# A change to a kernel

A Trainium2 kernel in raw Bass. Each change is traced through the code before it is run; then its result is given, and at the end why.

## The inputs

From the reference program:

~~~python
kernel_name = 'mk_rec_standalone_d1_rec_r8_85f9b7'
~~~

The reference program's inputs, by name, type and shape:

~~~text
r_sequence_ids: int32 [2048, 200]
r_retrieved_indices: int32 [2048, 50]
L0_rec_item_embeddings: float32 [12500, 512]
L0_rec_W_rec: float32 [512, 512]
L0_rec_b_rec: float32 [512]
L0_rec_gate_W: float32 [512, 1024]
L0_rec_gate_b: float32 [512]
L0_rec_proj_W: float32 [12500, 512]
L0_rec_proj_b: float32 [12500]
~~~

## The kernel

This version passes the check below. Parts that the changes do not touch are left out, as marked.

~~~python
import itertools
from collections import deque
from contextlib import ExitStack
import concourse.bass as bass
from concourse import mybir
F32 = mybir.dt.float32
F16 = mybir.dt.float16
BF16 = mybir.dt.bfloat16
I32 = mybir.dt.int32
I16 = mybir.dt.int16
U8 = mybir.dt.uint8
ALU = mybir.AluOpType
ACT = mybir.ActivationFunctionType
AX = mybir.AxisListType
P = 128
G = 512
KH = 4
H = 512
QUAD = 4
UNIT = 8
RING = 6
STAGE = 3
CVT = 3
SLOT = 2
GROUPS = 7
LANES = 2
LANE = 4
SUMMED = 4
NORM = 14
NORM_CHUNKS = 7
ROWS = 4
ROW_SLOTS = 3
BANKS = 5
COUNT_BANKS = 3
BOTH = (P - 1) * 65537
F16_TOP = 14
EXP_BIAS = 127
USER, TURN, GATE = range(3)
FIRST_TURN = [(kind, m) for kind in (TURN, USER, GATE) for m in range(KH)]
FIRST_USER = [(kind, m) for kind in (USER, TURN, GATE) for m in range(KH)]
ORDER = {0: FIRST_TURN, 1: FIRST_USER, 2: FIRST_USER, 3: FIRST_USER}
PASS = {
    0: dict(pool=10, pieces=(6, 7, 8, 9, 12, 13, 14, 15, 21, 22, 23, 24), square=16, sum=17, high=19, low=19, diff=20,
            mix=26, fsum=28, flow=29),
    1: dict(pool=34, pieces=(36, 36, 37, 37, 39, 39, 40, 40, 46, 46, None, None), square=41, sum=42, high=43, low=43,
            diff=44),
}
LOGITS = {
    1: dict(pieces=(None,) * 10 + (0, 0), mix=0, fsum=3, flow=4),
    2: dict(pool=109, pieces=(112, 114, 116, 118, 130, 131, 132, 133, 145, 147, 149, 151), square=134, sum=137, high=138,
            low=141, diff=142, mix=153, fsum=158, flow=160),
    3: dict(pool=173, pieces=(176, 178, 180, 182, 236, 237, 238, 239, 250, 252, 254, 256), square=241, sum=243, high=245,
            low=247, diff=249, mix=257, fsum=263, flow=265),
}
WEIGHTS = dict(sum=1, high=(3, 3, 4), low=(3, 3, 4))
STRIPS = dict(square=(34, 36), sum=(36, 38), high=(38, 41), low=(41, 44))
ADDS_PASS = (0, 28, 56, 114)
ADDS_END = 225
ALONE = 17
USERS_AT, USERS_STEPS = 270, 12
SUMS_AT = (296, 320)
class Plan:
    def __init__(self, seq_len, top_k, users, items, hidden):
        self.seq_len, self.top_k = seq_len, top_k
        self.users, self.items, self.hidden = users, items, hidden
        self.low_seq = seq_len - P
        self.chunks = -(-items // P)
        self.pairs = self.chunks // 2
        self.groups = users // G
        self.blocks = users // P
        self.quads = G // QUAD
        self.units = G // UNIT
        self.width = next(n for n in range(512, 0, -1) if items % n == 0)
        self.strips = items // self.width
        self.rounds = top_k // SLOT
        self.copies = 32
        assert self.chunks == 2 * self.pairs == NORM * NORM_CHUNKS and hidden == H
        assert self.groups == 4 and self.rounds * SLOT == top_k
        assert self.items + self.copies - 1 <= self.chunks * P
        self.place_batches()
    def quads_by(self, i, half=1):
        return max(0, min(self.quads, (2 * i + half - 5) * self.quads // 90))
    def units_by(self, i):
        return min(self.units, self.quads_by(i + 1) // 2 + 1)
    def place_batches(self):
        self.batches = [(b, r) for b in range(SUMMED, self.blocks) for r in range(self.rounds)]
        self.adds = [(b, r) for b, r in self.batches if r > 0]
        self.last_add = {b: k for k, (b, r) in enumerate(self.adds) if r == self.rounds - 1}
        self.group_of, self.freed_by, self.landed, self.mid_until = {}, {}, {}, 0
        lane = LANE // SLOT
        free = deque((group, None) for group in range(LANES * lane, GROUPS))
        free += [(group, ("lane", 1)) for group in range(lane, LANES * lane)]
        free.append((GROUPS, ("low",)))
        late = deque()
        uses = [0] * (GROUPS + 4)
        done = 0
        for batch in self.batches:
            while not free:
                b, r = self.adds[done]
                group = self.group_of[b, r]
                if group == GROUPS and done >= ADDS_PASS[3]:
                    self.mid_until = done + 1
                else:
                    free.append((group, ("add", done)))
                if done == ADDS_PASS[2] - 1:
                    free += [(group, ("lane", SUMMED - 1)) for group in range(lane)]
                if done == ADDS_PASS[3]:
                    free += [(GROUPS + 1 + a, ("cvt",)) for a in range(3)]
                if late and done >= late[0][0]:
                    free.append(late.popleft()[1])
                if r == self.rounds - 1:
                    late.append((done + 2, (self.group_of[b, 0], ("ret", b))))
                done += 1
            group, event = free.popleft()
            self.group_of[batch], self.freed_by[batch] = group, event
            uses[group] += 1
            self.landed[batch] = uses[group]
        assert self.mid_until > 0
def pooling_program(nc, pl, ids, ret_ids, emb, w_rec_t, b_rec, w_gate_t, b_gate, proj_t, proj_b,
                    emb_parts, pool_dram, ret_dram, out):
    NQ, NP, NG, NB, K = pl.chunks, pl.pairs, pl.groups, pl.blocks, pl.top_k
    NS, W = pl.strips, pl.width
    GROUP_BLOCKS = G // P
    LOADS = [(c, (0, 1)) for c in range(NS)] + [(c, (2,)) for c in range(ALONE)]
    LOADS += [(c, (3,)) for c in range(ALONE)]
    TURNS = len(LOADS)
    STEPS = [(t, g, b) for g in range(2) for t in range(2) for b in range(GROUP_BLOCKS)]
    STEPS += [(t, g, b) for t in range(2, TURNS) for g in LOADS[t][1] for b in range(GROUP_BLOCKS)]
    LAST = len(STEPS)
    PAIRS = (NS - ALONE) // 2
    FOURS = 4 * PAIRS
    B11, B21, B22, T1, T2, T4, T3 = range(7)
    def begun(t):
        return min(n for n, step in enumerate(STEPS) if step[0] == t)
    def ended(t):
        return 1 + max(n for n, step in enumerate(STEPS) if step[0] <= t)
    strip_steps = {"square": {9: 2}, "sum": {10: 2}, "high": {12: 2}, "low": {12: 2}}
    for t in range(3, TURNS):
        if t < NS:
            strip_steps["square"][begun(t - 1)] = t
            strip_steps["sum"][begun(t - 1) + 2] = t
        wide = len(LOADS[t - 1][1]) > 1
        strip_steps["high"][begun(t - 1) + (3 if wide else 0)] = t
        strip_steps["low"][begun(t - 1) + (4 if wide else 1)] = t
    low_at = {t: n for n, t in strip_steps["low"].items()}
    with ExitStack() as scope:
        def sem(name):
            return scope.enter_context(nc.semaphore(name))
        def sb(name, shape, dt):
            return scope.enter_context(nc.sbuf_tensor(name, shape, dt))
        counts = sb("counts", [P, 2 * NQ * G], U8)
        ring = sb("ring", [P, RING * 2 * 2 * H], F16)
        mid = sb("mid", [P, STAGE * 4096 + CVT * 2048], U8)
        keys = sb("keys", [P, 12288 + 2 * 8 * NQ * 2 * 2], U8)
        row_hots_t = sb("row_hots", [P, 2 * 8 * P * 2], F16)
        gathered = sb("gathered", [P, GROUPS * SLOT, H], F32)
        ret_rows = sb("ret_rows", [P, NB * K], I32)
        recip = sb("recip", [P, G], F32)
        pair_columns = sb("pair_columns", [P, P, 2], F16)
        ones_h = sb("ones_h", [P, P], F16)
        ones_f = sb("ones_f", [P, P], F32)
# ... lines 162 to 171 left out
        weight_sq = sb("weight_sq", [P, 4], F32)
        strip_sq = sb("strip_sq", [P, NS], F32)
        strip_scale = sb("strip_scale", [P, NS], F32)
        strip_unscale = sb("strip_unscale", [P, NS], F32)
        out_scale = sb("out_scale", [P, 2, 2], F32)
        def part_of(tile, at, bytes_, dt):
            return tile[:, at:at + bytes_].bitcast(dt)
        def heads(squares):
            return squares.bitcast(BF16).rearrange("p (n h) -> p n h", h=2)[:, :, 1]
# ... lines 181 to 229 left out
        SW = KH * W
# ... lines 231 to 248 left out
        banks_ps = scope.enter_context(nc.psum_tensor("banks_ps", [P, KH + COUNT_BANKS + 1, 512], F32))
# ... lines 250 to 269 left out
        def logit_bank(n):
            return (n + KH) % BANKS
# ... lines 272 to 358 left out
        def pair_source(i):
            if i in (B11, B21, B22):
                return pair_raw[:, i // B22, (0, 2, 2)[i]:(2, 4, 4)[i]]
            return pair_raw[:, 1, 0:2] if i == T3 else pair_sums[:, i - T1]
        def pair_factor(p, i):
            plain = 1 if i in (B11, B21, T4) else 0
            return pair_scale[:, p, plain:plain + 1]
        def four_of(q):
            return q // 4, 2 + q % 4 // 2, q % 2
        def product_bank(i):
            return banks_ps[:, i - 1, 0:W]
        def four_moved(q, n):
            return LAST + 4 * q + n
        def wait_pair(eng, p):
            g, i = divmod(p, NP)
            if i == NP - 1:
                eng.wait_ge(pooled_done, KH * (g + 1))
            else:
                eng.wait_ge(pair_pooled, g * (NP - 1) + i + 1)
        def staged(i):
            if STAGE <= i < 2 * STAGE:
                return early_stage[:, i - STAGE]
            return stage[:, i % STAGE]
        def staged_in(i):
            if STAGE <= i < 2 * STAGE:
                return early_in[i - STAGE], 16
            return stage_in[i % STAGE], 16 * (1 if i < STAGE else i // STAGE)
        def ring_loads(p):
            return sum(1 for q in range(NP, p + 1) if q % RING == p % RING)
        def wait_ret_stored(eng, block):
            if block < SUMMED:
                eng.wait_ge(lane_stored[block], 16)
            else:
                eng.wait_ge(ret_stored[block % 2], 16 * ((block - SUMMED) // 2 + 1))
        def lane_landed(block, a):
            turns = 1 if block < LANES else block - LANES + 2
            return 16 * turns * len(range(a, K, LANE))
        def adds_by_pass(g, i):
            if g <= 0:
                return 0
            return ADDS_PASS[g - 1] + min(ADDS_PASS[g] - ADDS_PASS[g - 1], (i + 1) * (ADDS_PASS[g] - ADDS_PASS[g - 1]) // 47)
        def products(places, at):
            cost = {USER: 3 * KH, TURN: KH, GATE: 6 * KH}
            return sum(cost[ORDER[g][piece][0]] for g, place in places.items() for piece in range(12)
                       if "pieces" in place and place["pieces"][piece] == at)
        pass_work = list(itertools.accumulate(16 + products(PASS, i) for i in range(NP)))
        block_work = list(itertools.accumulate(3 * KH + products(LOGITS, n) if n > LOGITS[1]["flow"] else 0
                                               for n in range(ADDS_END + 1)))
        def adds_in_last(i):
            first, last = ADDS_PASS[NG - 2:NG]
            return first + (last - first) * pass_work[i] // pass_work[-1]
        def adds_by_block(n):
            first, last = ADDS_PASS[NG - 1], len(pl.adds)
            return first if n < 0 else first + (last - first) * block_work[min(n, ADDS_END)] // block_work[-1]
        parts = emb_parts.rearrange("p (c t h) -> p c t h", t=2, h=H)
        table = emb.rearrange("p (c h) -> p c h", h=H)
# ... lines 415 to 417 left out
        def _(sp):
            def load_ids(g):
                if g > 0:
                    sp.wait_ge(ids_ready, g)
                sp.dma_start(raw, ids[:, g]).then_inc(ids_in, 16)
            def load_stage(i):
                sp.dma_start(staged(i), table[:, 2 * i:2 * i + 2]).then_inc(staged_in(i)[0], 16)
            def store_parts(i):
                sp.wait_ge(low_made, i + 1)
                sp.dma_start(parts[:, 2 * i:2 * i + 2], ring_v[:, i % RING]).then_inc(ring_stored[i % RING], 16)
            def load_parts(p):
                i = p % NP
                wait_pair(sp, p - RING)
                if p - RING < NP:
                    sp.wait_ge(ring_stored[p % RING], 16 * ((p - RING) // RING + 1))
                sp.wait_ge(ring_stored[i % RING], 16 * (i // RING + 1))
                sp.dma_start(ring_v[:, p % RING], parts[:, 2 * i:2 * i + 2]).then_inc(ring_in[p % RING], 16)
            def store_pool(g):
                sp.wait_ge(pooled_moved, KH * (g + 1))
                sp.dma_start(pool_dram[g], pool_out).then_inc(pool_stored, 16)
            def load_pool(g):
                sp.wait_ge(pool_stored, 16 * (g + 1))
                if g > 0:
                    sp.wait_ge(fused_low, g)
                else:
                    sp.wait_ge(weight_low, 3)
                sp.dma_start(pool_t, pool_dram[g]).then_inc(pool_in, 16)
            def load_strip(t):
                c = LOADS[t][0]
                if t >= 2:
                    sp.wait_ge(strip_low, t - 1)
                sp.dma_start(strip[:, t % 2], proj[:, :, c * W:(c + 1) * W]).then_inc(strip_in[t % 2], 16)
            def load_bias(t):
                c = LOADS[t][0]
                if t >= 2:
                    sp.wait_ge(logits_moved, ended(t - 2))
                sp.dma_start(bias[:, t % 2], proj_b.rearrange("(a n) -> a n", a=1)[:, c * W:(c + 1) * W]
                             .broadcast_to((P, W))).then_inc(bias_in[t % 2], 16)
            def load_pair(p):
                if p == 0:
                    sp.wait_ge(dense_made, 12 * NG)
                    sp.wait_ge(fused_low, NG)
                else:
                    sp.wait_ge(pair_low, 7 * p)
                for s in range(2):
                    c = ALONE + 2 * p + s
                    sp.dma_start(pair_raw[:, s], proj[:, :, c * W:(c + 1) * W]).then_inc(pair_raw_in, 16)
            def load_pair_bias(p):
                c = ALONE + 2 * p
                if p >= 2:
                    sp.wait_ge(logits_moved, four_moved(4 * (p - 1), 0))
                sp.dma_start(pair_bias[:, p % 2].rearrange("p s w -> p (s w)"),
                             proj_b.rearrange("(a n) -> a n", a=1)[:, c * W:(c + 2) * W].broadcast_to((P, 2 * W)))\
                    .then_inc(pair_bias_in[p % 2], 16)
            load_ids(0)
            sp.dma_start(ret_rows[:], ret_ids).then_inc(ret_ids_in, 16)
            sp.dma_start(b_rec_t[:], b_rec).then_inc(biases_in, 16)
            sp.dma_start(b_gate_t[:], b_gate).then_inc(biases_in, 16)
            for n in range(NORM):
                if n >= 3:
                    sp.wait_ge(norm_squared, n - 2)
                if n == 8:
                    load_ids(1)
                sp.dma_start(norm_stage[:, n % 3], emb[:, n * NORM_CHUNKS * H:(n + 1) * NORM_CHUNKS * H])\
                    .then_inc(norm_in[n % 3], 16)
            for i in range(2 * STAGE):
                load_stage(i)
            for i in range(NP):
                store_parts(i)
                if i < STAGE:
                    load_stage(i + 2 * STAGE)
                elif i >= 2 * STAGE and i + STAGE < NP:
                    load_stage(i + STAGE)
                if i == 17:
                    load_ids(2)
            for g in range(1, NG):
                for i in range(NP):
                    load_parts(g * NP + i)
                    if i == 12:
                        store_pool(g - 1)
                    if i == 20 and g == 1:
                        load_ids(3)
                    if g == NG - 2:
                        if i == 38:
                            sp.wait_ge(cvt_made, g * NP + 32)
                            sp.dma_start(raw_gate, w_gate_t.rearrange("(k p) n -> p k n", p=P)).then_inc(gate_in, 16)
                        if i == 46:
                            sp.wait_ge(cvt_made, g * NP + 40)
                            sp.dma_start(raw_rec, w_rec_t.rearrange("(k p) n -> p k n", p=P)).then_inc(rec_in, 16)
                    if g == NG - 1:
                        if i == 10:
                            load_pool(0)
                        if i == 35:
                            load_pool(1)
                        if i == 34:
                            sp.wait_ge(cvt_made, (NG - 1) * NP + strip_pairs)
                            load_strip(0)
                            load_strip(1)
            sp.wait_ge(cvt_made, (NG - 1) * NP + bias_pairs)
            load_bias(0)
            store_pool(NG - 1)
            for t in range(TURNS):
                if t + 2 < TURNS:
                    load_strip(t + 2)
                if t == 4:
                    load_pool(2)
                if t == 20:
                    load_pool(3)
                if t + 1 < TURNS:
                    load_bias(t + 1)
                if t == NS + ALONE + 4:
                    load_pair(0)
                    load_pair_bias(0)
                    load_pair_bias(1)
                if t == NS + ALONE + 12:
                    load_pair(1)
            for p in range(2, PAIRS):
                load_pair(p)
                load_pair_bias(p)
        @block0.gpsimd
        def _(pool):
            source = emb.rearrange("p (c h) -> (p c) h", h=H)
            def column(block, n):
                return bass.IndirectOffsetOnAxis(ret_rows[:, block * K + n:block * K + n + 1], 0)
            def gather_batch(block, r):
                group = pl.group_of[block, r]
                event = pl.freed_by[block, r]
                if event is not None:
                    kind = event[0]
                    if kind == "low":
                        pool.wait_ge(low_made, NP)
                    elif kind == "cvt":
                        pool.wait_ge(cvt_made, NG * NP)
                    elif kind in ("ret", "lane"):
                        wait_ret_stored(pool, event[1])
                    else:
                        pool.wait_ge(added, event[1] + 1)
                for a in range(SLOT):
                    pool.indirect_dma_start(slots[group][:, a], None, source, column(block, r * SLOT + a))\
                        .then_inc(gather_in[group], 16)
            def store_ret(block):
                pool.wait_ge(ret_made, block - SUMMED + 1)
                pool.dma_start(ret_dram[:, block], slots[pl.group_of[block, 0]][:, 0]).then_inc(ret_stored[block % 2], 16)
            def store_lane(block):
                pool.wait_ge(lane_made, block + 1)
                pool.dma_start(ret_dram[:, block], gathered[:, block % LANES * LANE if block < LANES else 0])\
                    .then_inc(lane_stored[block], 16)
            def gather_lane(block, turn):
                lane = block if block < LANES else 0
                for n in range(turn * LANE, min(turn * LANE + LANE, K)):
                    a = n % LANE
                    to, landed = gathered[:, lane * LANE + a], sum_in[lane][a]
                    if turn == 0:
                        pool.indirect_dma_start(to, None, source, column(block, n)).then_inc(landed, 16)
                    else:
                        pool.wait_ge(landed, lane_landed(block, a) - 16 * len(range(a, K, LANE)) + 16 * turn)
                        pool.indirect_dma_start(to, None, source, column(block, n), compute_op=ALU.add).then_inc(landed, 16)
            pool.iota(columns_i, [[1, P]], base=0, channel_multiplier=0)
            pool.iota(last_row_i, [[0, 1]], base=0, channel_multiplier=1)
            pool.memset(ones_h[:], 1.0)
            pool.memset(ones_f[:], 1.0)
            pool.memset(identity[:], 1.0)
            pool.drain().then_inc(columns_made, 1)
            pool.affine_select(out=identity[:], in_=identity[:], pattern=[[-1, P]], compare_op=ALU.is_equal,
                               fill=0.0, base=0, channel_multiplier=1)
            pool.drain().then_inc(consts_made, 1)
            pool.wait_ge(ret_rows_made, 1)
            turns = -(-K // LANE)
            for turn in range(turns):
                if 0 < turn < 7:
                    pool.wait_ge(hots_made, 9 * turn)
                elif turn >= 7:
                    pool.wait_ge(high_made, 4 + 6 * (turn - 7))
                for block in range(LANES):
                    gather_lane(block, turn)
            pool.wait_ge(ret_rows_made, 2)
            def load_ret(g):
                assert stored >= 4 * g + 4
                for block in range(4 * g, 4 * g + 4):
                    wait_ret_stored(pool, block)
                if g == 0:
                    pool.wait_ge(quad_counted, NG * pl.quads)
                else:
                    pool.wait_ge(gate_used, g)
                pool.dma_start(ret_raw, ret_dram[:, 4 * g:4 * g + 4]).then_inc(raw_in, 16)
            stored = SUMMED
            for index, (block, r) in enumerate(pl.batches):
                if index == 3:
                    store_lane(0)
                    store_lane(1)
                for turn in range(turns):
                    if index == 3 + 2 * turn:
                        if turn == 0:
                            wait_ret_stored(pool, 0)
                        gather_lane(2, turn)
                    if index == 33 + 3 * turn // 2:
                        if turn == 0:
                            wait_ret_stored(pool, 2)
                        gather_lane(3, turn)
                if index == 32:
                    store_lane(2)
                if index == 60:
                    store_lane(3)
                if index == 61:
                    load_ret(0)
                if index == 110:
                    load_ret(1)
                if index == 212:
                    load_ret(2)
                event = pl.freed_by[block, r]
                if event is not None and event[0] == "add":
                    while stored < NB and event[1] > pl.last_add[stored]:
                        store_ret(stored)
                        stored += 1
                gather_batch(block, r)
# ... lines 633 to 660 left out
        def _(dve):
# ... lines 662 to 678 left out
            def make_hots(n):
                u = n % pl.units
                if n >= 2:
                    dve.wait_ge(quad_counted, 2 * (n - 1))
                rk = row_key[:, u * 16:u * 16 + 16].rearrange("p (k a v) -> p k a v", a=1, v=2)
                ck = chunk_key[:, u * 16:u * 16 + 16].rearrange("p (k a v) -> p k a v", a=1, v=2)
                cols = pair_columns[:].rearrange("p (a c) v -> p a c v", a=1)
                dve.tensor_tensor(row_hots[:, n % 2], cols.broadcast_to((P, 8, P, 2)),
                                  rk.broadcast_to((P, 8, P, 2)), ALU.is_equal)
                dve.tensor_tensor(chunk_hots[:, n % 2], cols[:, :, 0:NQ].broadcast_to((P, 8, NQ, 2)),
                                  ck.broadcast_to((P, 8, NQ, 2)), ALU.is_equal).then_inc(hots_made, 1)
            def split_low(i):
                dve.wait_ge(high_made, i + 1)
                dve.scalar_tensor_tensor(ring_v[:, i % RING, :, 1, :], staged(i), small[:, 1:2],
                                         ring_v[:, i % RING, :, 0, :], ALU.mult, ALU.subtract).then_inc(low_made, 1)
            def make_recip(g, half):
                at = slice(half * G // 2, (half + 1) * G // 2)
                dve.wait_ge(present_counted, g + 1)
                dve.drain()
                dve.tensor_scalar(recip[:, at], spare_ps[:, at], 1.0, None, ALU.max)
                dve.drain()
                dve.reciprocal(recip[:, at], recip[:, at])
                dve.drain()
                dve.tensor_scalar(recip[:, at], recip[:, at], small[:, 2:3], None, ALU.mult)
                if half == 1:
                    dve.drain().then_inc(recip_made, 1)
            def move_pooled(g):
                if g > 0:
                    dve.wait_ge(pool_stored, 16 * g)
                for m in range(KH):
                    dve.wait_ge(pooled_done, KH * g + m + 1)
                    dve.tensor_tensor(pool_out[:, m], pooled_ps[:, m], recip[:], ALU.mult).then_inc(pooled_moved, 1)
            def finish_lane(block):
                at = (block if block < LANES else 0) * LANE
                for a in range(LANE):
                    dve.wait_ge(sum_in[at // LANE][a], lane_landed(block, a))
                dve.tensor_tensor(gathered[:, at:at + 2], gathered[:, at:at + 2], gathered[:, at + 2:at + 4], ALU.add)
                dve.drain()
                dve.tensor_tensor(gathered[:, at], gathered[:, at], gathered[:, at + 1], ALU.add).then_inc(lane_made, 1)
            def add_batch(k):
                block, r = pl.adds[k]
                total, more = pl.group_of[block, 0], pl.group_of[block, r]
                if r == 1:
                    dve.wait_ge(gather_in[total], 16 * SLOT * pl.landed[block, 0])
                dve.wait_ge(gather_in[more], 16 * SLOT * pl.landed[block, r])
                dve.drain()
                dve.tensor_tensor(slots[total], slots[total], slots[more], ALU.add).then_inc(added, 1)
                if r == pl.rounds - 1:
                    dve.drain()
                    dve.tensor_tensor(slots[total][:, 0], slots[total][:, 0], slots[total][:, 1], ALU.add)\
                        .then_inc(ret_made, 1)
            def users_over_rows(g):
                dve.wait_ge(dense_moved, 12 * g + 8)
                dve.drain()
                dve.tensor_tensor(user_t, user_t, ret_t, ALU.subtract)
            def mix(g, part):
                dve.drain()
                if part == 0:
                    dve.wait_ge(dense_moved, 12 * (g + 1))
                    dve.tensor_tensor(user_t, user_t, gate_t, ALU.mult)
                    dve.drain().then_inc(gate_used, 1)
                else:
                    dve.tensor_tensor(user_t, user_t, ret_t, ALU.add).then_inc(fused_made, 1)
            def scale_fused(g):
                dve.wait_ge(fused_summed, g + 1)
                dve.drain()
                scale_from_squares(dve, spare_ps[:, 4 + g:5 + g], expo[:], fused_scale[:, g:g + 1],
                                   fused_unscale[:, g:g + 1])
                dve.drain().then_inc(fused_scaled, 1)
            def fused_part(g, part):
                return fused[g // 2][:, part, :, (g % 2) * G:(g % 2 + 1) * G]
            def low_fused(g):
                dve.wait_ge(fused_high, g + 1)
                dve.scalar_tensor_tensor(fused_part(g, 1), user_t, fused_scale[:, g:g + 1], fused_part(g, 0),
                                         ALU.mult, ALU.subtract).then_inc(fused_low, 1)
            def scale_strip(c):
                dve.wait_ge(strip_summed, c + 1)
                dve.drain()
                scale_from_squares(dve, spare_ps[:, c % 2:c % 2 + 1], expo[:], strip_scale[:, c:c + 1],
                                   strip_unscale[:, c:c + 1])
                dve.drain().then_inc(strip_scaled, 1)
            def low_strip(t):
                c = LOADS[t][0]
                dve.wait_ge(strip_high, t + 1)
                dve.scalar_tensor_tensor(strip_parts[:, t % 2, 1], strip[:, t % 2], strip_scale[:, c:c + 1],
                                         strip_parts[:, t % 2, 0], ALU.mult, ALU.subtract).then_inc(strip_low, 1)
            def scale_out(t, first, last):
                c, at = LOADS[t][0], first - LOADS[t][1][0]
                dve.drain()
                dve.tensor_scalar(out_scale[:, t % 2, at:at + last - first], fused_unscale[:, first:last],
                                  strip_unscale[:, c:c + 1], None, ALU.mult)
            def scale_pairs():
                scales = strip_scale[:, ALONE:NS].rearrange("p (n s) -> p n s", s=2)
                unscales = strip_unscale[:, ALONE:NS].rearrange("p (n s) -> p n s", s=2)
                dve.wait_ge(dense_made, 12 * NG)
                dve.drain()
# ... lines 775 to 783 left out
            def join_users(g):
                dve.drain()
                dve.tensor_tensor(whole, fused_part(g, 0), fused_part(g, 1), ALU.add)
            def sum_users(g, i):
                half = G // 2
                dve.drain()
                if i == 1:
                    dve.tensor_tensor(user_sums[:, 0], whole[:, 0:2, half:], whole[:, 2:4, half:], ALU.add)
                elif i == 2:
                    dve.tensor_tensor(user_sums[:, 1], user_sums[:, 0], whole[:, 0:2, :half], ALU.subtract)
                elif i == 3:
                    dve.tensor_tensor(user_sums[:, 2], whole[:, 0:2, :half], whole[:, 0:2, half:], ALU.subtract)
                else:
                    dve.tensor_tensor(user_sums[:, 3], whole[:, 2:4, :half], user_sums[:, 1], ALU.subtract)
                    dve.drain().then_inc(users_summed, 1)
            def low_users(g):
                dve.wait_ge(users_high, g - 1)
                dve.scalar_tensor_tensor(sum_parts[:, g - 2, 1], user_sums, 0.25, sum_parts[:, g - 2, 0],
                                         ALU.mult, ALU.subtract).then_inc(users_low, 1)
# ... lines 803 to 817 left out
            def low_pair(p, i):
                dve.wait_ge(pair_high, 7 * p + i + 1)
                dve.scalar_tensor_tensor(pair_parts[p % 2][:, i, 1], pair_source(i), pair_factor(p, i),
                                         pair_parts[p % 2][:, i, 0], ALU.mult, ALU.subtract).then_inc(pair_low, 1)
            def prepare_pair(p, quarter, at):
                if p is None:
                    return
                if quarter == 0:
                    sum_pair(p, at)
                elif quarter == 2:
                    low_pair(p, at)
                elif quarter == 3 and at < 3:
                    low_pair(p, 4 + at)
            def scale_weights():
                dve.wait_ge(weight_summed, 1)
                for w in range(2):
                    dve.drain()
                    scale_from_squares(dve, spare_ps[:, 8 + w:9 + w], expo[:], weight_scale[:, w:w + 1],
                                       weight_unscale[:, w:w + 1])
                dve.drain()
                dve.tensor_scalar(user_unscale, weight_unscale[:, 0:1], small[:, 2:3], None, ALU.mult)
                dve.drain().then_inc(weight_scaled, 1)
            def low_weight(w):
                scale = weight_scale[:, 0:1] if w == 0 else weight_scale[:, 1:2]
                dve.wait_ge(weight_high, w + 1)
                dve.scalar_tensor_tensor(weight_parts[w][:, 1], weight_raws[w], scale, weight_parts[w][:, 0],
                                         ALU.mult, ALU.subtract).then_inc(weight_low, 1)
            def low_pool(g):
                dve.wait_ge(pool_high, g + 1)
                dve.scalar_tensor_tensor(pool_parts[:, 1], pool_t, small[:, 1:2], pool_parts[:, 0],
                                         ALU.mult, ALU.subtract).then_inc(pool_low, 1)
            def scale_both(g):
                dve.wait_ge(both_summed, g + 1)
                dve.drain()
                scale_from_squares(dve, spare_ps[:, 10 + g:11 + g], expo[:], both_scale[:, g:g + 1],
                                   gate_unscale[:, g:g + 1])
                dve.drain()
                dve.tensor_scalar(gate_unscale[:, g:g + 1], gate_unscale[:, g:g + 1], weight_unscale[:, 1:2], None, ALU.mult)
                dve.drain().then_inc(both_scaled, 1)
            def low_both(g, part):
                if part == 0:
                    dve.wait_ge(both_high, 2 * g + 1)
                    dve.scalar_tensor_tensor(user_parts[:, 1], user_t, both_scale[:, g:g + 1], user_parts[:, 0],
                                             ALU.mult, ALU.subtract).then_inc(both_low, 1)
                else:
                    dve.wait_ge(both_high, 2 * g + 2)
                    for half in range(2):
                        at = slice(half * KH // 2, (half + 1) * KH // 2)
                        dve.scalar_tensor_tensor(ret_low[half], ret_t[:, at], both_scale[:, g:g + 1], ret_high[:, at],
                                                 ALU.mult, ALU.subtract).then_inc(both_low, 1)
            def dense_parts(at, places):
                if places is PASS:
                    for w in range(3):
                        if WEIGHTS["low"][w] == at:
                            low_weight(w)
                for g, place in places.items():
# ... lines 874 to 876 left out
                    for part in range(2):
                        if "low" in place and place["low"] + apart * part == at:
                            low_both(g, part)
                    if place.get("diff") == at:
                        users_over_rows(g)
                    for part in range(2):
                        if "mix" in place and place["mix"] + apart * part == at:
                            mix(g, part)
                    if place.get("flow") == at:
                        low_fused(g)
            def dense_scales(at, places):
                if places is PASS and WEIGHTS["sum"] == at:
                    scale_weights()
                for g, place in places.items():
                    if place.get("sum") == at:
                        scale_both(g)
                    if place.get("fsum") == at:
                        scale_fused(g)
            dve.wait_ge(columns_made, 1)
# ... lines 896 to 933 left out
            for g in range(NG):
# ... lines 935 to 939 left out
                for i in range(NP):
# ... lines 941 to 956 left out
                    if g == NG - 1:
                        dense_parts(i, PASS)
                        for c in range(2):
                            if STRIPS["low"][c] == i:
                                low_strip(c)
                        for k in range(adds_in_last(i - 1) if i > 0 else ADDS_PASS[NG - 2], adds_in_last(i)):
                            add_batch(k)
                        dense_scales(i, PASS)
                        for c in range(2):
                            if STRIPS["sum"][c] == i:
                                scale_strip(c)
                    else:
# ... lines 969 to 980 left out
            for n, (t, g, b) in enumerate(STEPS):
# ... lines 982 to 992 left out
                elif v % 2 == 1:
                    for m in (n - 1, n):
                        dve.wait_ge(logits_made, m + 1)
                        dve.scalar_tensor_tensor(rows[:, r % ROW_SLOTS, m % ROWS], banks_ps[:, logit_bank(m), 0:W],
                                                 one, bias[:, t % 2], ALU.mult, ALU.add).then_inc(logits_moved, 1)
                if n in strip_steps["sum"]:
                    scale_strip(strip_steps["sum"][n])
                if n in strip_steps["low"]:
                    made = strip_steps["low"][n]
                    low_strip(made)
                    ready = [group for group in LOADS[made][1] if group == 0 or LOGITS[group]["flow"] < n]
                    if ready:
                        scale_out(made, ready[0], ready[-1] + 1)
                        dve.drain()
                dense_scales(n, LOGITS)
                dense_parts(n, LOGITS)
                if n == LOGITS[1]["flow"]:
                    scale_out(0, 1, 2)
                    scale_out(1, 1, 2)
                    dve.drain()
                if n == LOGITS[3]["flow"]:
                    for made in range(NS, TURNS):
                        if low_at[made] <= n < ended(made) and 3 in LOADS[made][1]:
                            scale_out(made, 3, 4)
                    dve.drain()
                for k in range(adds_by_block(n - 1), adds_by_block(n)):
                    add_batch(k)
                if n == USERS_AT:
                    scale_pairs()
                for g in (2, 3):
                    at = n - USERS_AT - USERS_STEPS * (g - 2)
                    if at == 0:
                        join_users(g)
# ... lines 1026 to 1029 left out
                for p in range(2):
                    at = n - SUMS_AT[p]
                    if 0 <= at < 4:
                        sum_pair(p, at)
# ... lines 1034 to 1071 left out
        def _(act):
            def move_quad(q):
                g, k = divmod(q, pl.quads)
                act.wait_ge(quad_counted, q + 1)
                act.activation(counts_v[:, g % 2, :, k * QUAD:(k + 1) * QUAD],
                               count_ps[:, q % COUNT_BANKS, 0:QUAD * NQ].rearrange("p (u c) -> p c u", u=QUAD),
                               ACT.Copy).then_inc(quad_moved, 1)
            def square_norm(n):
                act.wait_ge(norm_in[n % 3], 16 * (n // 3 + 1))
                act.activation(norm_stage[:, n % 3], norm_stage[:, n % 3], ACT.Square, accum_out=norm[:, n:n + 1])\
                    .then_inc(norm_squared, 1)
            def split_high(i):
                act.wait_ge(*staged_in(i))
                if i >= RING:
                    wait_pair(act, i - RING)
                    act.wait_ge(ring_stored[i % RING], 16 * (i // RING))
                act.activation(ring_v[:, i % RING, :, 0, :], staged(i), ACT.Copy, scale=small[:, 1:2])\
                    .then_inc(high_made, 1)
            def widen(p):
                g, i = divmod(p, NP)
                if i == 0:
                    act.wait_ge(quad_moved, (g + 1) * pl.quads)
                if p >= CVT:
                    wait_pair(act, p - CVT)
                act.activation(cvt[:, p % CVT], counts_v[:, g % 2, 2 * i:2 * i + 2], ACT.Copy).then_inc(cvt_made, 1)
            def square_weight(w):
                act.wait_ge((rec_in, gate_in, gate_in)[w], 16)
                act.wait_ge(cvt_made, (NG - 2) * NP + 8)
                if w != 1:
                    act.wait_ge(weight_squared, 1 if w == 2 else 2)
                act.activation(weight_junk, weight_raws[w], ACT.Square, accum_out=weight_sq[:, w:w + 1])\
                    .then_inc(weight_squared, 1)
            def high_weight(w):
                act.wait_ge(weight_scaled, 1)
                if w == 2:
                    act.wait_ge(weight_low, 2)
                scale = weight_scale[:, 0:1] if w == 0 else weight_scale[:, 1:2]
                act.activation(weight_parts[w][:, 0], weight_raws[w], ACT.Copy, scale=scale).then_inc(weight_high, 1)
            def high_pool(g):
                act.wait_ge(pool_in, 16 * (g + 1))
                if g == 0:
                    act.wait_ge(weight_low, 3)
                act.activation(pool_parts[:, 0], pool_t, ACT.Copy, scale=small[:, 1:2]).then_inc(pool_high, 1)
# ... lines 1115 to 1135 left out
            def square_both(g):
                act.wait_ge(dense_moved, 12 * g + 8)
                act.activation(user_junk, user_t, ACT.Square, accum_out=both_sq[:, 2 * g:2 * g + 1])
                act.activation(ret_junk, ret_t, ACT.Square, accum_out=both_sq[:, 2 * g + 1:2 * g + 2])\
                    .then_inc(both_squared, 1)
            def high_both(g):
                act.wait_ge(both_scaled, g + 1)
                act.activation(user_parts[:, 0], user_t, ACT.Copy, scale=both_scale[:, g:g + 1]).then_inc(both_high, 1)
                act.activation(ret_high, ret_t, ACT.Copy, scale=both_scale[:, g:g + 1]).then_inc(both_high, 1)
            def square_fused(g):
                act.wait_ge(fused_made, g + 1)
                act.activation(ret_t, user_t, ACT.Square, accum_out=fused_sq[:, g:g + 1]).then_inc(fused_squared, 1)
            def high_fused(g):
                act.wait_ge(fused_scaled, g + 1)
                if g == 0:
                    act.wait_ge(quad_counted, NG * pl.quads)
                    act.wait_ge(present_counted, NG)
                if g == 2:
                    act.wait_ge(pool_stored, 16 * NG)
                    act.wait_ge(added, pl.mid_until)
                act.activation(fused[g // 2][:, 0, :, (g % 2) * G:(g % 2 + 1) * G], user_t, ACT.Copy,
                               scale=fused_scale[:, g:g + 1]).then_inc(fused_high, 1)
            def dense_step(at, places):
                if places is PASS:
                    for w in range(3):
                        if WEIGHTS["high"][w] == at:
                            high_weight(w)
                for g, place in places.items():
                    if place.get("pool") == at:
                        high_pool(g)
                    for piece in range(12):
                        if "pieces" in place and place["pieces"][piece] == at:
                            move_dense(g, piece)
                    if place.get("square") == at:
                        square_both(g)
                    if place.get("high") == at:
                        high_both(g)
                    if "mix" in place and place["mix"] + (1 if g > 1 else 0) == at:
                        square_fused(g)
                    if place.get("fsum") == at:
                        high_fused(g)
            def square_strip(c):
                act.wait_ge(strip_in[c % 2], 16 * (c // 2 + 1))
                if c > 2:
                    act.wait_ge(logits_made, ended(c - 2))
                junk = strip2_junk if c == 2 else square_junk[:, c % 2]
                act.activation(junk, strip[:, c % 2], ACT.Square, accum_out=strip_sq[:, c:c + 1])\
                    .then_inc(strip_squared, 1)
            def high_strip(t):
                c = LOADS[t][0]
                act.wait_ge(strip_in[t % 2], 16 * (t // 2 + 1))
                act.wait_ge(strip_scaled, c + 1)
                if t >= 2:
                    act.wait_ge(logits_made, ended(t - 2))
                act.activation(strip_parts[:, t % 2, 0], strip[:, t % 2], ACT.Copy, scale=strip_scale[:, c:c + 1])\
                    .then_inc(strip_high, 1)
            def store_rows(r):
                t, g, b = STEPS[r * ROWS]
                c = LOADS[t][0]
                first = g * GROUP_BLOCKS
                act.wait_ge(logits_moved, ROWS * (r + 1))
                act.dma_start(out.rearrange("(b p) i -> p b i", p=P)[:, first:first + ROWS, c * W:(c + 1) * W],
                             rows[:, r % ROW_SLOTS]).then_inc(rows_stored[r % ROW_SLOTS], 16)
            def high_users(g):
                act.wait_ge(users_summed, g - 1)
                act.wait_ge(logits_made, 2 * GROUP_BLOCKS * NS)
                act.activation(sum_parts[:, g - 2, 0], user_sums, ACT.Copy, scale=0.25).then_inc(users_high, 1)
            def high_pair(p, i):
# ... lines 1204 to 1216 left out
            def store_four(q):
                p, g, j = four_of(q)
                c, r = ALONE + 2 * p, LAST // ROWS + q
                at = g * GROUP_BLOCKS + j
                act.wait_ge(logits_moved, four_moved(q, 4))
                act.dma_start(out.rearrange("(b p) i -> p b i", p=P)[:, at:at + 3:2, c * W:(c + 2) * W],
                             rows[:, r % ROW_SLOTS].rearrange("p (b s) w -> p b (s w)", b=2))\
                    .then_inc(rows_stored[r % ROW_SLOTS], 16)
# ... lines 1225 to 1238 left out
            for g in range(NG):
                moved = 0
                for i in range(NP):
# ... lines 1242 to 1257 left out
                    else:
                        dense_step(i, PASS)
                        for c in range(2):
                            if STRIPS["square"][c] == i:
                                square_strip(c)
                            if STRIPS["high"][c] == i:
                                act.wait_ge(cvt_made, NP * (NG - 1) + strip_pairs + strip_pairs)
                                high_strip(c)
            for n in range(LAST):
                if n in strip_steps["square"]:
                    square_strip(strip_steps["square"][n])
                dense_step(n, LOGITS)
                if n in strip_steps["high"]:
                    high_strip(strip_steps["high"][n])
                if n >= ROWS + 2 and n % ROWS == 2:
                    store_rows(n // ROWS - 1)
                for g in (2, 3):
                    if n == USERS_AT + USERS_STEPS * (g - 2) + 6:
                        high_users(g)
                for p in range(2):
                    if 4 <= n - SUMS_AT[p] < 11:
                        high_pair(p, n - SUMS_AT[p] - 4)
            for q in range(FOURS):
                p, g, j = four_of(q)
# ... lines 1282 to 1304 left out
        def _(pe):
            def count_present(g):
                pe.wait_ge(ids_ready, g + 1)
                if g > 0:
                    pe.wait_ge(recip_made, g)
                asked = present[:].rearrange("p (k t v) -> p k t v", t=2, v=2)
                for part in range(2):
                    last = pe.matmul(spare_ps.rearrange("p (k v) -> p k v", v=2), ones_h[:], asked[:, :, part, :],
                                     start=(part == 0), stop=(part == 1))
                last.then_inc(present_counted, 1)
# ... lines 1315 to 1327 left out
            def pool_half(g, i, half):
# ... lines 1329 to 1345 left out
                if i < NP - 1 and half == 1:
                    last.then_inc(pair_pooled, 1)
            def split_products(to, weights, high, low, m, first, last):
                for k in range(KH):
                    for at, (w, x) in enumerate(((0, high[k]), (0, low[k]), (1, high[k]))):
                        done = pe.matmul(to, weights[:, w, k, m * P:(m + 1) * P], x,
                                         start=(first and k == 0 and at == 0), stop=(last and k == KH - 1 and at == 2))
                return done
            def dense_piece(g, s):
# ... lines 1355 to 1359 left out
                if kind == USER:
                    pe.wait_ge(weight_low, 3)
                    pe.wait_ge(pool_low, g + 1)
                    high, low = ([pool_parts[:, t, k] for k in range(KH)] for t in range(2))
                    last = split_products(to, w_rec, high, low, m, True, True)
                elif kind == TURN:
                    pe.wait_ge(raw_in, 16 * (g + 1))
                    for b in range(4):
                        last = pe.transpose(to[:, b * P:(b + 1) * P], ret_raw[:, b, m * P:(m + 1) * P], identity[:])
                else:
                    pe.wait_ge(both_low, 3 * g + 3)
                    high, low = ([user_parts[:, t, k] for k in range(KH)] for t in range(2))
                    split_products(to, w_gate[:, :, 0:KH], high, low, m, True, False)
                    high, low = [ret_high[:, k] for k in range(KH)], [ret_low[k // 2][:, k % 2] for k in range(KH)]
                    last = split_products(to, w_gate[:, :, KH:2 * KH], high, low, m, False, True)
                last.then_inc(dense_made, 1)
            sums_made = {"weight": 0, "both": 0, "fused": 0, "strip": 0}
            def wait_sums_read(kind):
                pe.wait_ge(recip_made, NG)
                if sums_made["weight"] > 0:
                    pe.wait_ge(weight_scaled, sums_made["weight"])
                if sums_made["both"] > 0:
                    pe.wait_ge(both_scaled, sums_made["both"])
                if sums_made["fused"] > 0:
                    pe.wait_ge(fused_scaled, sums_made["fused"])
                if sums_made["strip"] > 0:
                    pe.wait_ge(strip_scaled, sums_made["strip"])
                sums_made[kind] += 1
            def sum_weights():
                wait_sums_read("weight")
                pe.wait_ge(weight_squared, 3)
                pe.matmul(spare_ps[:, 8:9], heads(ones_f[:]), heads(weight_sq[:, 0:1]), start=True, stop=True)
                pe.matmul(spare_ps[:, 9:10], heads(ones_f[:]), heads(weight_sq[:, 1:2]), start=True, stop=False)
                pe.matmul(spare_ps[:, 9:10], heads(ones_f[:]), heads(weight_sq[:, 2:3]), start=False, stop=True)\
                    .then_inc(weight_summed, 1)
            def sum_both(g):
                wait_sums_read("both")
                pe.wait_ge(both_squared, g + 1)
                pe.matmul(spare_ps[:, 10 + g:11 + g], heads(ones_f[:]), heads(both_sq[:, 2 * g:2 * g + 1]), start=True, stop=False)
                pe.matmul(spare_ps[:, 10 + g:11 + g], heads(ones_f[:]), heads(both_sq[:, 2 * g + 1:2 * g + 2]), start=False, stop=True)\
                    .then_inc(both_summed, 1)
            def sum_fused(g):
                wait_sums_read("fused")
                pe.wait_ge(fused_squared, g + 1)
                pe.matmul(spare_ps[:, 4 + g:5 + g], heads(ones_f[:]), heads(fused_sq[:, g:g + 1]), start=True, stop=True)\
                    .then_inc(fused_summed, 1)
            def dense_step(at, places):
                if places is PASS and WEIGHTS["sum"] == at:
                    sum_weights()
                for g, place in places.items():
                    for piece in range(12):
                        if "pieces" in place and place["pieces"][piece] == at:
                            dense_piece(g, piece)
                    if place.get("sum") == at:
                        sum_both(g)
                    if place.get("fsum") == at:
                        sum_fused(g)
            def sum_strip(c):
                wait_sums_read("strip")
                pe.wait_ge(strip_squared, c + 1)
                pe.matmul(spare_ps[:, c % 2:c % 2 + 1], heads(ones_f[:]), heads(strip_sq[:, c:c + 1]), start=True, stop=True)\
                    .then_inc(strip_summed, 1)
# ... lines 1422 to 1446 left out
            for g in range(NG):
                counted = 0
                for i in range(NP):
# ... lines 1450 to 1458 left out
                    if g == NG - 1:
                        dense_step(i, PASS)
                        for c in range(2):
                            if STRIPS["sum"][c] == i:
                                sum_strip(c)
            for n in range(LAST):
                make_logits(n)
                if n in strip_steps["sum"]:
                    sum_strip(strip_steps["sum"][n])
                dense_step(n, LOGITS)
            def product(to, users, strips, made):
                for k in range(2):
                    for f, w in ((0, 0), (0, 1), (1, 0)):
                        last = pe.matmul(to, users[:, f, k], strips[:, w, k], start=(k == 0 and f == 0 and w == 0),
                                         stop=(k == 1 and f == 1))
                last.then_inc(made, 1)
            def users_of(q, row, column):
                p, g, j = four_of(q)
                at = g % 2 * G + (j + 2 * row) * P
                return fused[g // 2][:, :, 2 * column:2 * column + 2, at:at + P]
            def sums_of(q, i):
                p, g, j = four_of(q)
                return sum_parts[:, g - 2, :, i - 1, :, j * P:(j + 1) * P]
# ... lines 1482 to 1526 left out
def kernel(r_sequence_ids, r_retrieved_indices, L0_rec_item_embeddings, L0_rec_W_rec, L0_rec_b_rec,
# ... lines 1528 to 1552 left out
    args = [nc.dram_tensor(name, a.shape, mybir.dt.from_np(a.dtype), kind="ExternalInput").ap()
            for name, a in arrays.items()]
    emb_parts = nc.dram_tensor("emb_parts", (P, pl.chunks * 2 * hidden), F16, kind="Internal").ap()
    pool_dram = nc.dram_tensor("pool_dram", (pl.groups, P, KH, G), F32, kind="Internal").ap()
    ret_dram = nc.dram_tensor("ret_dram", (P, pl.blocks, hidden), F32, kind="Internal").ap()
    out = nc.dram_tensor("logits", (users, items), F32, kind="ExternalOutput").ap()
# ... lines 1559 to 1562 left out
~~~

## The check

Each version is built for the chip and then run in the instruction-level simulator with its race detector on. The run must end, and the outputs must be finite and agree with the reference within bounds. A version can fail by a data race, a semaphore race, a deadlock, NaN or inf, wrong values, a read of memory that it has not written, or a refusal by the build. The simulator fills memory that was never written with NaN and refuses most reads of bytes that still belong to an earlier tile. The race detector takes semaphore waits and drains, with what follows from them, as order. Queue order serves between TensorE's matmuls and transposes, except in the row-tile case below; on another engine it does not order a compute instruction's write after an earlier compute instruction's read, whatever the distance. It also counts as data races, when nothing orders them, two engines on one PSUM bank and 32-partition quadrant, reads included; two matmuls from different row tiles of one tiling mode into one bank and quadrant; and two Pool instructions in which different Q7 cores both read or both write the same 16 partitions, the cores being counted from each operand's start partition. A wait on an engine's compute instruction covers its earlier compute instructions. Most reads of SBUF or PSUM bytes last written under another tensor's name are refused, padding included.

## Change 1, to the kernel above

~~~diff
--- before.py
+++ after.py
@@ -49,16 +49,16 @@
     1: dict(pieces=(None,) * 10 + (0, 0), mix=0, fsum=3, flow=4),
     2: dict(pool=109, pieces=(112, 114, 116, 118, 130, 131, 132, 133, 145, 147, 149, 151), square=134, sum=137, high=138,
             low=141, diff=142, mix=153, fsum=158, flow=160),
-    3: dict(pool=173, pieces=(176, 178, 180, 182, 236, 237, 238, 239, 250, 252, 254, 256), square=241, sum=243, high=245,
-            low=247, diff=249, mix=257, fsum=263, flow=265),
+    3: dict(pool=173, pieces=(176, 178, 180, 182, 228, 229, 230, 231, 242, 244, 246, 248), square=233, sum=235, high=237,
+            low=239, diff=241, mix=249, fsum=255, flow=257),
 }
 WEIGHTS = dict(sum=1, high=(3, 3, 4), low=(3, 3, 4))
 STRIPS = dict(square=(34, 36), sum=(36, 38), high=(38, 41), low=(41, 44))
 ADDS_PASS = (0, 28, 56, 114)
-ADDS_END = 225
-ALONE = 17
-USERS_AT, USERS_STEPS = 270, 12
-SUMS_AT = (296, 320)
+ADDS_END = 217
+ALONE = 15
+USERS_AT, USERS_STEPS = 262, 12
+SUMS_AT = (288, 304)
 class Plan:
     def __init__(self, seq_len, top_k, users, items, hidden):
         self.seq_len, self.top_k = seq_len, top_k
@@ -529,7 +529,7 @@
                     load_pair(0)
                     load_pair_bias(0)
                     load_pair_bias(1)
-                if t == NS + ALONE + 12:
+                if t == NS + ALONE + 10:
                     load_pair(1)
             for p in range(2, PAIRS):
                 load_pair(p)
~~~

### Trace

1. Diff, in order.
 - `LOGITS[3]`: pieces 4 to 11, square, sum, high, low, diff, mix, fsum and flow all move 8 steps earlier. `pool` and pieces 0 to 3 stay. This touches the group 3 dense work, `spare_ps` and `raw_in`.
 - `ADDS_END` 225→217: schedule of `add_batch`, semaphore `added`.
 - `ALONE` 17→15: `LOADS`, `TURNS`, `STEPS`, `LAST`, `PAIRS`, `FOURS`, and the indices into `strip_scale` and `out`.
 - `USERS_AT` 270→262 and `SUMS_AT` (296,320)→(288,304): `whole`, `user_sums`, `sum_parts`, `pair_sums`, `pair_parts`.
 - `load_pair(1)` is issued at `NS + ALONE + 10` instead of +12: `pair_raw`.

2. Sizes. `chunks == 98` gives NP = 49 and items between 12417 and 12513. The item count by the printed input shapes, 12500 (width 500, 25 strips), fits. NS = 25 makes NS-ALONE even: 8 before, 10 now. Thus PAIRS goes 4→5, FOURS 16→20, TURNS 59→55. STEPS = 200 + 60 + 60 = 320 (before: 336). Strips 0..14 go singly for groups 2 and 3, and pairs cover 15..24, so every output column is covered. `c = ALONE + 2*p + s` ends at 15+8+1 = 24, in bounds.

3. Row stores. LAST = 320 is divisible by ROWS, so singles use r 0..79 and fours use r = 80..99. Before it was 84 + 16 = 100 stores as well, so the total per `rows_stored` slot is unchanged. The first four now lands in slot 80 % 3 = 2 instead of 0. `store_four` derives its slot from `LAST // ROWS + q`. The matching DVE tail lines are left out.

4. Is group 3's dense result ready before its first logits? Group 2 singles start at 200, and turn 25+k begins at 200+4k. Group 3 begins at turn 40, step 260. `flow=257` precedes it by 3, as 265 preceded 268. At n=257, `low_at[40]` = begun(39)+1 = 256+1 = 257, so `low_at[made] <= n < ended(made)` includes turn 40. The `ready` test `flow < n` is false at 257, so `scale_out` is done once, by the flow branch. Turn 41 has low_at 261 > 257 and goes through `ready`. Each strip factor is made exactly once.

5. Could PE, ACT and DVE disagree in the order of group 3's work? All read the same dictionary, and all moved entries keep their distances. The moved interval 228..257 lies wholly in the four-step turns, as 236..265 did. A shift of 8 is two turns, so strip slot parity and the phase against high/low strip stay. Strip sums end before 200, since only t<NS enters `sum`. `wait_sums_read` covers the rewritten `spare_ps` columns. The banks of `dense_piece` are left out.

6. Is the retrieval sum there for the TURN pieces at 228? `adds_by_block(217)` reaches `len(pl.adds)`, 11 steps before 228, the former distance 225→236. `block_work` now ends at index 217, so its total is no larger and every prefix fraction is at least as large: adds come earlier, never later. That keeps `added >= mid_until` for `high_fused(2)` at step 158 reachable.
 Can an earlier add wait for a gather that the pool has put behind something later? `load_ret(2)` at index 212 waits `gate_used` 2, given by mix(1,0) at n=0 ahead of step 0's adds. Its other waits are on stores of already finished blocks. The place of `load_ret(3)` is left out. If it follows the batches, its wait `gate_used` 3 is met at 153. No cycle appears.

7. Users' sums. `join_users(2)` at 262 follows flow 257 by 5, as 270 followed 265. `high_users(2)` is at 268, join(3) at 274, high(3) at 280. `logits_made >= 200` in `high_users` holds. All comes before `SUMS_AT[0]` = 288 by the old margin.

8. SP queue for pair 0. At t = 44, `load_strip(46)` and `load_bias(45)` come first; the latter waits `logits_moved` ≥ ended(43) = 276. Then `load_pair(0)` waits `dense_made` 48 and `fused_low` 4, both done near 257. DVE needs the pair at 288. The load is issued in time, with no circular wait.

9. SP queue for pair 1, the sensitive one. At t = 50: `load_strip(52)` waits `strip_low` 51, and low of turn 50 is at begun(49)+1 = 297. `load_bias(51)` waits `logits_moved` ≥ ended(49) = 300, moved by DVE at or before about step 301. `load_pair(1)` waits `pair_low` 7. ACT makes pair 0's highs at steps 292..298; DVE's low steps are left out, but they have to fall near there. `sum_pair(1)` on DVE is at 304, after all of these. Had the old +12 stayed, t = 52 would put `load_bias(53)` (wait 308) ahead, and DVE at 304 would wait for ever; the third edit avoids this.

10. Does blocking SP at `load_pair(1)` starve a strip? Until about 300, DVE needs low strips up to turn 50, and turn 51 at 301. Strip 52 is already issued. Strip 53 is needed at begun(52) = 308 and bias 52 also at 308, both queued right after pair 1. `load_bias(52)` waits 304 moves. DVE's block at 304 depends only on `load_pair(1)`, which precedes it in the SP queue. No cycle.

11. Does pair 1 overwrite `pair_raw` or `pair_sums` too early with only 16 steps between the pairs? `pair_low` 7 is incremented by DVE after `high_pair`'s seven (each low waits `pair_high`), so all reads of pair 0 are covered before the load. `sum_pair(1)` comes after the same lows on DVE. Pair 1 uses `pair_parts[1]`, a different buffer, with highs at 308..314 < 320, so the loop `4 <= n - SUMS_AT[p] < 11` runs fully.

12. Fifth pair. `load_pair(p)` for 2,3,4 waits 14, 21, 28 lows. `load_pair_bias(4)` waits `four_moved(12,0)`: the bias slot of pair 2 is free once the first 12 fours (pairs 0..2) are moved. Sound. The `pair_scale` shape, the tail loops and the release of `pair_parts[p % 2]` are left out; the printed formulas are in PAIRS and p.

13. Space and numbers. The only growth visible is a few bytes of scale columns at most. Pairs use the same split fp16 products over two more strips, so the error per element does not grow by kind.

14. Bank handover at the end: the last logits bank is (319+4)%5 = 3 instead of 4, and the products use banks 0..6. The waits there are left out; `product_bank` itself is fixed, and a wait on LAST would serve either case.

15. Forecast: the shifts are consistent, and no race or cycle follows from the printed lines. The riskiest access is the DMA of pair 1 into `pair_raw` and its place in the SP queue. It is closed by `sp.wait_ge(pair_low, 7 * p)` and by the move to `NS + ALONE + 10`, whose preceding bias wait is 300, under the DVE step 304. What remains is hidden tail code that may be tied to four pairs or to LAST mod 5.

Verdict before the run: it passes the check (chance of passing: 85 in 100).

### Result

The version passed the check.

## Why change 1 passed

A near version deadlocked:

~~~text
DeadlockException: Deadlock detected!
simulate(): machine quiescent with 7 timeline(s) still parked — deadlock:
  Core 0: SP waits for DVE, DVE waits for SP.
  Core 0: SP is stuck at I-924 (DMACopy, kernel.py:449): strip_low (Sem204) is 52 and must be >= 53. DVE I-7768 (TensorScalarPtr, kernel.py:763) would add 1, but comes 3 instructions after I-7764, where DVE is stuck; 2 more instructions would add to it.
  Core 0: DVE is stuck at I-7764 (TensorTensor, kernel.py:810): pair_raw_in (Sem210) is 32 and must be >= 64. SP I-928 (DMACopy, kernel.py:464) would add 16, but comes 2 instructions after I-924, where SP is stuck; 7 more instructions would add to it.
[cut]
~~~

From that version to this one:

~~~diff
--- before.py
+++ after.py
@@ -530,5 +530,5 @@
                     load_pair_bias(0)
                     load_pair_bias(1)
-                if t == NS + ALONE + 12:
+                if t == NS + ALONE + 10:
                     load_pair(1)
             for p in range(2, PAIRS):
~~~

The place easiest to break is pair 1's turn in SP's in-order queue. `SUMS_AT[1]` = 304 makes DVE run `sum_pair(1, 0)` at step 304, which needs `pair_raw_in` 64. With `if t == NS + ALONE + 10:` the load sits at t = 50. Ahead of it, `load_strip(52)` waits `strip_low` 51, given at step 297, and `load_bias(51)` waits `logits_moved` 300. Both are met before 304. `load_pair(1)` then waits `pair_low` 7, pair 0's seven lows; the highs before them fall at steps 292 to 298, and the DVE calls are left out.

The near version keeps `+ 12`, so t = 52. There `load_strip(54)` comes first and waits `sp.wait_ge(strip_low, t - 1)` = 53. That count comes from `low_strip(52)` at begun(51) + 1 = 305, behind DVE's step 304. The message shows this cycle: SP at I-924 with `strip_low` 52 of 53, DVE at I-7764 with `pair_raw_in` 32 of 64, and the load two instructions after I-924.

The deciding rule comes from code and message: a DMA that feeds a DVE step must not queue behind a wait that only a later DVE step satisfies. The kernel before the change passed with +12 because t = 54 waited for a low at step 313, before its sum at 320.

On a chip. No chip run of this version is shown, and a pass in the simulator leaves that open.

The trace in hindsight. The forecast was right. Step 9 decided it: it found the queue place of `load_pair(1)` and foresaw the deadlock of the old `+ 12`. Step 9 picked the later blocker: "t = 52 would put `load_bias(53)` (wait 308) ahead". That wait is there, yet `load_strip(54)` stands before it and stops SP first, at `strip_low` 53. Step 2 took 12500 items; the message fits its 55 turns (53 plus 2 more increments) and 5 pairs (2 loads done, 8 to come). Steps 3, 5, 6, 9, 11, 12 and 14 leaned partly on left-out lines. The pass settles their doubts about the tail, the banks and `load_ret(3)` for the simulator only.

To carry over. When a step that consumes a DMA is moved earlier, recompute every wait queued ahead of that DMA on its issuing engine, the strip load as well as the bias load, and check that each is met before the consumer's new step.
